# Attention phase: probability buffer merged into one in-place tile, value products batched per head, block schedule shifted

A Trainium2 kernel in raw Bass, reviewed for correctness before it was run.

## The reference

~~~python
import numpy as np
import jax
import jax.numpy as jnp
def _softmax(x, axis=-1):
    return jax.nn.softmax(x, axis=axis)
def _gelu(x):
    return jax.nn.gelu(x, approximate=True)
def _silu(x):
    return jax.nn.silu(x)
def _sigmoid(x):
    return jax.nn.sigmoid(x)
def _layernorm(x, axis=-1, eps=1e-05):
    m = jnp.mean(x, axis=axis, keepdims=True)
    v = jnp.var(x, axis=axis, keepdims=True)
    return (x - m) / jnp.sqrt(v + eps)
def _scatter_add(tgt, idx, src, axis=0):
    return tgt.at[idx].add(src)
def _segment_sum(src, seg, n):
    return jax.ops.segment_sum(src, seg, n)
kernel_name = 'mk_adj_preln_d4_adj_r2_de08dc'
def setup_inputs(seed: int=0):
    np.random.seed(seed)
    _w = jnp.asarray
    def _rec_inputs():
        import jax
        import jax.numpy as jnp
        _gk = jax.random.key(seed)
        x = -0.0003929 + 0.9999 * jax.random.normal(jax.random.fold_in(_gk, 1), (8, 1024, 256), jnp.float32)
        _a = jax.random.bernoulli(jax.random.fold_in(_gk, 2), 0.015625, (1024, 1024))
        _a = jnp.logical_or(_a, jnp.swapaxes(_a, -1, -2))
        _a = jnp.logical_or(_a, jnp.eye(1024, dtype=bool))
        _af = _a.astype(jnp.float32)
        _af = _af * jax.random.uniform(jax.random.fold_in(_gk, 3), (1024, 1024), jnp.float32, 0.05, 1)
        adj = _af
        return (x, adj)
    x, adj = _rec_inputs()
    def _L0_gnn_setup():
        import jax, jax.numpy as jnp
        import numpy as np
        B, N, D, O = (8, 2048, 256, 256)
        key = jax.random.key(seed)
        k1, k2, k3, k4 = jax.random.split(key, 4)
        x = jax.random.normal(k1, (B, N, D), dtype=jnp.float32)
        adj = jax.random.uniform(k2, (N, N), dtype=jnp.float32)
        weight = jax.random.normal(k3, (D, O), dtype=jnp.float32) * 0.02
        bias = jax.random.normal(k4, (O,), dtype=jnp.float32) * 0.02
        return {'x': x, 'adj': adj, 'weight': weight, 'bias': bias}
    _L0_gnn_all = _L0_gnn_setup()
    _L0_gnn_in = {k: v for k, v in _L0_gnn_all.items() if k in ('weight', 'bias')}
    del _L0_gnn_all
    def _L1_gnn_setup():
        import jax, jax.numpy as jnp
        import numpy as np
        B, N, F_IN, F_OUT = (16, 1024, 256, 256)
        key = jax.random.key(seed)
        k1, k2, k3 = jax.random.split(key, 3)
        x = jax.random.normal(k1, (B, N, F_IN), dtype=jnp.float32)
        adj = jax.random.uniform(k2, (N, N), dtype=jnp.float32)
        bound = np.sqrt(6.0 / F_OUT)
        weight = jax.random.uniform(k3, (F_IN, F_OUT), dtype=jnp.float32, minval=-bound, maxval=bound)
        bias = jnp.zeros((F_OUT,), dtype=jnp.float32)
        return {'x': x, 'adj': adj, 'weight': weight, 'bias': bias}
    _L1_gnn_all = _L1_gnn_setup()
    _L1_gnn_in = {k: v for k, v in _L1_gnn_all.items() if k in ('weight', 'bias')}
    del _L1_gnn_all
    def _L2_gnn_setup():
        import jax, jax.numpy as jnp
        import numpy as np
        B, N, D, H = (16, 1025, 256, 8)
        LN_EPS = 1e-05
        def _make_mask(key, n):
            n_proto = n - 1
            adj = jax.random.bernoulli(key, 0.03, (n_proto, n_proto)).astype(jnp.float32)
            adj = jnp.clip(adj + adj.T + jnp.eye(n_proto, dtype=jnp.float32), 0.0, 1.0)
            mask = jnp.zeros((n, n), dtype=jnp.float32)
            mask = mask.at[0, :].set(1.0).at[:, 0].set(1.0)
            mask = mask.at[1:, 1:].set(adj)
            return mask
        key = jax.random.key(seed)
        ks = jax.random.split(key, 7)
        s = 1.0 / np.sqrt(D)
        return {'x': jax.random.normal(ks[0], (B, N, D), dtype=jnp.float32), 'w_qkv': jax.random.uniform(ks[1], (D, 3 * D), dtype=jnp.float32, minval=-s, maxval=s), 'w_proj': jax.random.uniform(ks[2], (D, D), dtype=jnp.float32, minval=-s, maxval=s), 'b_proj': jnp.zeros((D,), dtype=jnp.float32), 'ln_gamma': jnp.ones((D,), dtype=jnp.float32), 'ln_beta': jnp.zeros((D,), dtype=jnp.float32), 'attn_mask': _make_mask(ks[3], N)}
    _L2_gnn_all = _L2_gnn_setup()
    _L2_gnn_in = {k: v for k, v in _L2_gnn_all.items() if k in ('w_qkv', 'w_proj', 'b_proj', 'ln_gamma', 'ln_beta')}
    del _L2_gnn_all
    def _L3_gnn_setup():
        import jax, jax.numpy as jnp
        import numpy as np
        B, N, D, H = (4, 1024, 256, 8)
        HD = D // H
        key = jax.random.key(seed)
        ks = jax.random.split(key, 10)
        x = jax.random.normal(ks[0], (B, N, D), dtype=jnp.float32)
        adj = (jax.random.uniform(ks[1], (N, N)) < 0.1).astype(jnp.float32)
        s = 1.0 / np.sqrt(D)
        Wq = jax.random.normal(ks[2], (D, D), dtype=jnp.float32) * s
        Wk = jax.random.normal(ks[3], (D, D), dtype=jnp.float32) * s
        Wv = jax.random.normal(ks[4], (D, D), dtype=jnp.float32) * s
        Wo = jax.random.normal(ks[5], (D, D), dtype=jnp.float32) * s
        bq = jnp.zeros((D,), jnp.float32)
        bk = jnp.zeros((D,), jnp.float32)
        bv = jnp.zeros((D,), jnp.float32)
        bo = jnp.zeros((D,), jnp.float32)
        return {'x': x, 'adj': adj, 'Wq': Wq, 'bq': bq, 'Wk': Wk, 'bk': bk, 'Wv': Wv, 'bv': bv, 'Wo': Wo, 'bo': bo}
    _L3_gnn_all = _L3_gnn_setup()
    _L3_gnn_in = {k: v for k, v in _L3_gnn_all.items() if k in ('Wq', 'bq', 'Wk', 'bk', 'Wv', 'bv', 'Wo', 'bo')}
    del _L3_gnn_all
    return {'x': x, 'adj': adj, 'L0_gnn_weight': _L0_gnn_in['weight'], 'L0_gnn_bias': _L0_gnn_in['bias'], 'L1_gnn_weight': _L1_gnn_in['weight'], 'L1_gnn_bias': _L1_gnn_in['bias'], 'L2_gnn_w_qkv': _L2_gnn_in['w_qkv'], 'L2_gnn_w_proj': _L2_gnn_in['w_proj'], 'L2_gnn_b_proj': _L2_gnn_in['b_proj'], 'L2_gnn_ln_gamma': _L2_gnn_in['ln_gamma'], 'L2_gnn_ln_beta': _L2_gnn_in['ln_beta'], 'L3_gnn_Wq': _L3_gnn_in['Wq'], 'L3_gnn_bq': _L3_gnn_in['bq'], 'L3_gnn_Wk': _L3_gnn_in['Wk'], 'L3_gnn_bk': _L3_gnn_in['bk'], 'L3_gnn_Wv': _L3_gnn_in['Wv'], 'L3_gnn_bv': _L3_gnn_in['bv'], 'L3_gnn_Wo': _L3_gnn_in['Wo'], 'L3_gnn_bo': _L3_gnn_in['bo']}
def reference(x, adj, L0_gnn_weight, L0_gnn_bias, L1_gnn_weight, L1_gnn_bias, L2_gnn_w_qkv, L2_gnn_w_proj, L2_gnn_b_proj, L2_gnn_ln_gamma, L2_gnn_ln_beta, L3_gnn_Wq, L3_gnn_bq, L3_gnn_Wk, L3_gnn_bk, L3_gnn_Wv, L3_gnn_bv, L3_gnn_Wo, L3_gnn_bo):
    import jax
    import jax.numpy as jnp
    def _L0_gnn_ref(x, adj, weight, bias):
        import jax, jax.numpy as jnp
        import numpy as np
        B, N, D, O = (8, 2048, 256, 256)
        y = jnp.einsum('nm,bmd->bnd', adj, x)
        out = jnp.einsum('bnd,do->bno', y, weight) + bias
        return out
    def _L1_gnn_ref(x, adj, weight, bias):
        import jax, jax.numpy as jnp
        import numpy as np
        B, N, F_IN, F_OUT = (16, 1024, 256, 256)
        deg = adj.sum(axis=1)
        deg_inv_sqrt = jnp.where(deg > 0, jax.lax.rsqrt(deg), 0.0)
        norm_adj = adj * deg_inv_sqrt[:, None] * deg_inv_sqrt[None, :]
        support = jnp.einsum('bni,io->bno', x, weight)
        output = jnp.einsum('nm,bmo->bno', norm_adj, support)
        return output + bias
    def _L2_gnn_ref(x, w_qkv, w_proj, b_proj, ln_gamma, ln_beta, attn_mask):
        import jax, jax.numpy as jnp
        import numpy as np
        B, N, D, H = (16, 1025, 256, 8)
        LN_EPS = 1e-05
        def _make_mask(key, n):
            n_proto = n - 1
            adj = jax.random.bernoulli(key, 0.03, (n_proto, n_proto)).astype(jnp.float32)
            adj = jnp.clip(adj + adj.T + jnp.eye(n_proto, dtype=jnp.float32), 0.0, 1.0)
            mask = jnp.zeros((n, n), dtype=jnp.float32)
            mask = mask.at[0, :].set(1.0).at[:, 0].set(1.0)
            mask = mask.at[1:, 1:].set(adj)
            return mask
        b, n, d = x.shape
        hd = d // H
        scale = hd ** (-0.5)
        qkv = (x @ w_qkv).reshape(b, n, 3, H, hd).transpose(2, 0, 3, 1, 4)
        q, k, v = (qkv[0], qkv[1], qkv[2])
        attn = jnp.einsum('bhnd,bhmd->bhnm', q, k) * scale
        attn = jnp.where(attn_mask[None, None] == 0, -jnp.inf, attn)
        attn = jax.nn.softmax(attn, axis=-1)
        o = jnp.einsum('bhnm,bhmd->bhnd', attn, v).transpose(0, 2, 1, 3).reshape(b, n, d)
        o = o @ w_proj + b_proj
        mu = jnp.mean(o, axis=-1, keepdims=True)
        var = jnp.mean(jnp.square(o - mu), axis=-1, keepdims=True)
        ln = (o - mu) * jax.lax.rsqrt(var + LN_EPS) * ln_gamma + ln_beta
        return o + ln
    def _L3_gnn_ref(x, adj, Wq, bq, Wk, bk, Wv, bv, Wo, bo):
        import jax, jax.numpy as jnp
        import numpy as np
        B, N, D, H = (4, 1024, 256, 8)
        HD = D // H
        b, n, d = x.shape
        q = (x @ Wq + bq).reshape(b, n, H, HD)
        k = (x @ Wk + bk).reshape(b, n, H, HD)
        v = (x @ Wv + bv).reshape(b, n, H, HD)
        scores = jnp.einsum('bqhd,bkhd->bhqk', q, k) / jnp.sqrt(jnp.float32(HD))
        scores = scores + (1.0 - adj)[None, None, :, :] * -1000000000.0
        attn = jax.nn.softmax(scores, axis=-1)
        out = jnp.einsum('bhqk,bkhd->bqhd', attn, v).reshape(b, n, d)
        return out @ Wo + bo
    h = jnp.maximum(_layernorm(x, axis=-1), 0.0)
    x = x + _L0_gnn_ref(h, adj, L0_gnn_weight, L0_gnn_bias)
    h = jnp.maximum(_layernorm(x, axis=-1), 0.0)
    x = x + _L1_gnn_ref(h, adj, L1_gnn_weight, L1_gnn_bias)
    h = jnp.maximum(_layernorm(x, axis=-1), 0.0)
    x = x + _L2_gnn_ref(h, L2_gnn_w_qkv, L2_gnn_w_proj, L2_gnn_b_proj, L2_gnn_ln_gamma, L2_gnn_ln_beta, adj)
    h = jnp.maximum(_layernorm(x, axis=-1), 0.0)
    x = x + _L3_gnn_ref(h, adj, L3_gnn_Wq, L3_gnn_bq, L3_gnn_Wk, L3_gnn_bk, L3_gnn_Wv, L3_gnn_bv, L3_gnn_Wo, L3_gnn_bo)
    return x
_drawn_inputs = setup_inputs
def setup_inputs(seed=0):
    import zlib
    import numpy as np
    out = dict(_drawn_inputs(seed))
    spreads = {'L1_gnn_bias': (0.0, 0.1),
     'L2_gnn_b_proj': (0.0, 0.1),
     'L2_gnn_ln_gamma': (1.0, 0.2),
     'L2_gnn_ln_beta': (0.0, 0.1),
     'L3_gnn_bq': (0.0, 0.1),
     'L3_gnn_bk': (0.0, 0.1),
     'L3_gnn_bv': (0.0, 0.282),
     'L3_gnn_bo': (0.0, 0.267)}
    factors = {'L0_gnn_bias': 8.0}
    for name, (base, spread) in spreads.items():
        noise = np.random.default_rng([zlib.crc32(name.encode()), seed]).standard_normal(out[name].shape)
        drawn = base * np.exp(spread * noise) if base else spread * noise
        out[name] = jnp.asarray(drawn.astype(out[name].dtype))
    for name, factor in factors.items():
        out[name] = (out[name] * factor).astype(out[name].dtype)
    return out
~~~

## The kernel before

This version passed the check below.

Parts that the change does not touch are left out, as marked.

~~~python
from contextlib import ExitStack
import concourse.bass as bass
from concourse import mybir
F32 = mybir.dt.float32
F32R = mybir.dt.float32r
ALU = mybir.AluOpType
ACT = mybir.ActivationFunctionType
AX_X = mybir.AxisListType.X
P = 128
EPS = 1e-5
HEADS = 8
BIG = 3.0e38
def wait_apart(eng, begun, sem, value):
    value = value if isinstance(value, int) else eng.to_reg(value)
    eng.wait_ge(begun, 1)
    eng.wait_ge(sem, value)
def make_identity(nc, pool, ident, made):
    nc.gpsimd.memset(ident[:], 0.0).then_inc(made, 1)
    pool.wait_ge(made, 1)
    nc.gpsimd.affine_select(out=ident[:], in_=ident[:], compare_op=ALU.not_equal, fill=1.0, base=0,
                            pattern=[[-1, P]], channel_multiplier=1).then_inc(made, 1)
def graph_phase(nc, a, x_mid, mask):
    B, N, D = a["x"].shape
    NT, DC = N // P, D // P
    HALF = N // 2
    HT = HALF // P
    SLOTS = 4
    ROUNDS = B // SLOTS
    YG = 2 * DC
    with ExitStack() as ctx:
        def sb(name, shape, dt=F32):
            return ctx.enter_context(nc.sbuf_tensor("g_" + name, shape, dt))
        def sem(name):
            return ctx.enter_context(nc.semaphore("g_" + name))
# ... lines 35 to 58 left out
        ps = [ctx.enter_context(nc.psum_tensor(f"g_ps{i}", [P, 512], F32)) for i in range(8)]
# ... lines 60 to 86 left out
        AT = 2 * NT
# ... lines 88 to 92 left out
        def _(sp):
            sp.dma_start(x_sb[0][:], x_rows(a["x"], 0)).then_inc(x_in[0], 16)
            for t in range(NT):
                sp.dma_start(mask[:, t, :], a["adj"][t * P:(t + 1) * P, :]).then_inc(adj_in[t // HT], 16)
            for layer, name in enumerate(("L0_gnn", "L1_gnn")):
                sp.dma_start(w_raw[:, layer], a[name + "_weight"].rearrange("(c p) o -> p c o", p=P)).then_inc(w_in, 16)
# ... lines 99 to 111 left out
        @block.tensor
        def _(pe):
            mm = nc.tensor.matmul
            pe.wait_ge(made, 2)
            for n in range(AT):
                m, nh = n % NT, n // NT
                pe.wait_ge(adj_in[nh], 16 * HT)
                if n >= 8:
                    pe.wait_ge(at_free, n - 7)
                for i in range(HT):
                    last = nc.tensor.transpose(ps[n % 8][:, i * P:(i + 1) * P],
# ... lines 123 to 129 left out
            def y_group(job, g, s):
                nh, c = g // DC, g % DC
                pe.wait_ge(y_free, 4 * job + g + 1)
                for m in range(NT):
                    stat = (h_hi[s][:, m, c * P:(c + 1) * P], h_lo[s][:, m, c * P:(c + 1) * P])
# ... lines 135 to 137 left out
            def w_blocks(job, layer, qs):
                for q in qs:
                    pe.wait_ge(y_free, 4 * job + DC * (q // 2 + 1) + 4)
                    pe.wait_ge(w_free, 4 * job + q + 1)
                    for i in range(2):
                        t = 2 * q + i
# ... lines 144 to 147 left out
                    last.then_inc(w_mm, 1)
            pe.wait_ge(at_free, AT)
            pe.wait_ge(w_split, 1)
            with pe.Fori(0, ROUNDS) as rnd:
                for m in range(8):
                    job = 8 * rnd + m
                    layer, _, s = job_of(m)
                    pe.wait_ge(h_done, job + 1)
                    y_group(job, 0, s)
                    if m > 0:
# ... lines 158 to 211 left out
        def _(dve):
# ... lines 213 to 250 left out
            def add_out(job, qs):
                layer, s, _ = job_of(job % 8)
                dve.wait_ge(xb_done, job + 1)
                for q in qs:
                    dve.wait_ge(w_mm, 4 * job + q + 1)
                    for i in range(2):
                        t = 2 * q + i
                        last = nc.vector.scalar_tensor_tensor(
                            out=x_sb[s][:, t, :], in0=w_ps[q][:, i * D:(i + 1) * D],
                            scalar=deg_is[:, t:t + 1] if layer else 1.0, in1=x_sb[s][:, t, :],
                            op0=ALU.mult, op1=ALU.add)
                    last.then_inc(w_free, 1)
            ln_stats(0)
            norm_split(0)
            for n in range(AT):
                m, nh = n % NT, n // NT
                dve.wait_ge(at_hi, n + 1)
                cols = slice(nh * HALF, (nh + 1) * HALF)
                nc.vector.tensor_tensor(adjT_lo[:, m, cols], ps[n % 8][:], adjT_hi[:, m, cols].bitcast(F32),
                                        op=ALU.subtract).then_inc(at_free, 1)
            dve.wait_ge(w_hi_done, 1)
            nc.vector.tensor_tensor(w_lo[:], w_raw[:], w_hi[:].bitcast(F32), op=ALU.subtract).then_inc(w_split, 1)
            for t in range(NT):
                nc.vector.memset(spare[:, t:t + 1], 0.0).then_inc(y_free if t < 4 else w_free, 1)
            jobs = 8 * ROUNDS
            for job in range(jobs):
# ... lines 277 to 286 left out
                y_lo(job, 3)
                if job % 8 == 7:
                    add_out(job, (2, 3))
                if job == 1:
                    dve.wait_ge(deg_done, NT)
                    for t in range(NT):
                        nc.vector.tensor_scalar(mask[:, t, :], mask[:, t, :], 0.0, BIG, ALU.is_equal, ALU.mult).then_inc(mask_done, 1)
            dve.wait_ge(mask_done, NT)
UNITS = 64
EARLY = [(5, ("norm", 3)), (6, ("turn", 0)), (8, ("out", 0)), (9, ("turn", 1)), (11, ("out", 1)),
         (12, ("turn", 2)), (14, ("out", 2)), (15, ("turn", 3)), (17, ("out", 3))]
MID = [(18, ("qk", 1, 0, 0)), (20, ("qk", 1, 1, 0)), (21, ("norm", 0)), (22, ("qk", 1, 0, 1)),
       (24, ("qk", 1, 1, 1)), (37, ("norm", 1)), (53, ("norm", 2))]
NEXT = [(38, ("h", 0, 0)), (39, ("h", 0, 1)), (40, ("h", 1, 0)), (41, ("h", 1, 1)),
        (43, ("v", 0)), (45, ("v", 1)), (46, ("v", 2)), (48, ("v", 3)),
        (50, ("qk", 0, 0, 0)), (51, ("qk", 0, 1, 0)), (54, ("qk", 0, 0, 1)), (55, ("qk", 0, 1, 1))]
PER_JOB = len(EARLY) + len(MID) + len(NEXT)
def blocks_of(first, core, more):
    table = sorted((EARLY if not first else []) + (MID if core else []) + (NEXT if more else []))
    skip = len(EARLY) if first else 0
    return {step: (skip + i, what) for i, (step, what) in enumerate(table)}
def attention_phase(nc, a, x_mid, x_mid2, out, mask):
    B, N, D = a["x"].shape
    NT, DC = N // P, D // P
    HD = D // HEADS
    HALF = N // 2
    HT = HALF // P
    JOBS = 2 * B
    SCALE = float(HD) ** -0.5
    GH = P // HD
    RING = 4
    XE = 3
    with ExitStack() as ctx:
        def sb(name, shape, dt=F32):
            return ctx.enter_context(nc.sbuf_tensor("t_" + name, shape, dt))
        def sem(name):
            return ctx.enter_context(nc.semaphore("t_" + name))
        def pb(name, width):
            return ctx.enter_context(nc.psum_tensor("t_" + name, [P, width], F32))
        ident = sb("ident", [P, P])
        w_hi = [sb(f"w_hi{i}", [P, DC, 4 * D], F32R) for i in range(2)]
        w_lo = [sb(f"w_lo{i}", [P, DC, 4 * D], F32R) for i in range(2)]
        b_qk = sb("b_qk", [P, 2, 2, 2])
        b_v = sb("b_v", [P, 1, D])
# ... lines 331 to 333 left out
        xa = sb("xa", [P, NT, D])
        hT_hi = sb("hT_hi", [P, DC, N], F32R)
        hT_lo = sb("hT_lo", [P, DC, N], F32R)
        st_hi = [sb(f"st_hi{i}", [P, N], F32R) for i in range(2)]
        st_lo = [sb(f"st_lo{i}", [P, N], F32R) for i in range(2)]
        q4 = [sb(f"q4_{i}", [P, N], F32R) for i in range(2)]
        k4 = [sb(f"k4_{i}", [P, N], F32R) for i in range(2)]
        v_sb = sb("v", [P, NT, D])
        T = [sb(f"T{i}", [P, N]) for i in range(RING)]
        PT = [sb(f"PT{i}", [P, 4, NT, P]) for i in range(2)]
        low = sb("low", [P, RING])
        rsum = sb("rsum", [P, UNITS])
        rinv = sb("rinv", [P, UNITS])
        ot_sb = sb("ot", [P, 512])
        o_sb = sb("o", [P, NT, D])
        oT_hi = sb("oT_hi", [P, 512], F32R)
        oT_lo = sb("oT_lo", [P, 512], F32R)
        xe = [sb(f"xe{i}", [P, 2, D]) for i in range(XE)]
        proj = [sb(f"proj{i}", [P, 2, D]) for i in range(2)]
# ... lines 353 to 363 left out
        pt_ps = [pb(f"pt_ps{i}", 512) for i in range(2)]
        ot_ps = pb("ot_ps", 512)
        g_ps = pb("g_ps", 512)
        made = sem("made")
# ... lines 368 to 386 left out
        tr_done = [sem(f"tr_done{i}") for i in range(2)]
        pt_done = [sem(f"pt_done{i}") for i in range(2)]
        av_done = sem("av_done")
        ot_done = sem("ot_done")
        rinv_done = sem("rinv_done")
        xe_in = [sem(f"xe_in{i}") for i in range(4)]
        v_moved = sem("v_moved")
        xe_biased = sem("xe_biased")
        x_stored = sem("x_stored")
# ... lines 396 to 405 left out
        FIRST_BLOCKS = len(NEXT)
        def block_at(job, k):
            return PER_JOB * job + FIRST_BLOCKS - len(EARLY) + k
        def jobs(eng, body):
            body(0, 0, None, 0)
            with eng.Fori(1, B - 1) as job:
                body(job, 0, 0, 0)
            body(B - 1, 0, 0, 1)
            body(B, 1, 0, 1)
            with eng.Fori(B + 1, JOBS - 1) as job:
                body(job, 1, 1, 1)
            body(JOBS - 1, 1, 1, None)
        def tail_block(k):
            return block_at(JOBS, k) - len(NEXT)
        def x_of(layer, batch):
            return (x_mid, x_mid2)[layer][batch]
        @block.sync
        def _(sp):
            sp.dma_start(xa[:], x_of(0, 0).rearrange("(t p) d -> p t d", p=P)).then_inc(xa_in, 16)
            raw = [PT[i][:].rearrange("p a b c -> p (a b c)")[:, 0:2 * 4 * D].rearrange("p (c o) -> p c o", c=DC)
                   for i in range(2)]
            sp.dma_start(raw[0][:, :, 0:3 * D], a["L2_gnn_w_qkv"].rearrange("(c p) o -> p c o", p=P)).then_inc(raw_in[0], 16)
            sp.dma_start(raw[0][:, :, 3 * D:], a["L2_gnn_w_proj"].rearrange("(c p) o -> p c o", p=P)).then_inc(raw_in[0], 16)
            for i, name in enumerate(("Wq", "Wk", "Wv", "Wo")):
                sp.dma_start(raw[1][:, :, i * D:(i + 1) * D],
                             a["L3_gnn_" + name].rearrange("(c p) o -> p c o", p=P)).then_inc(raw_in[1], 16)
            for dst, name in ((b_v, "L3_gnn_bv"), (b_out[0], "L2_gnn_b_proj"), (b_out[1], "L3_gnn_bo"),
                              (gamma, "L2_gnn_ln_gamma"), (beta, "L2_gnn_ln_beta")):
                sp.dma_start(dst[:, 0, :], a[name].partition_broadcast(P)).then_inc(bias_in, 16)
            for w, name in enumerate(("L3_gnn_bq", "L3_gnn_bk")):
                for g in range(2):
                    sp.dma_start(b_qk[:, 1, w, g:g + 1], a[name][g * P:(g + 1) * P].rearrange("(p o) -> p o", o=1)).then_inc(bias_in, 16)
            def load_head(job, h, slot_free, staged):
                s, rows = h % 2, slice((h % GH) * HD, (h % GH + 1) * HD)
                if slot_free is not None:
                    wait_apart(sp, raw_in[0], s_done, slot_free)
                if staged is not None:
                    sp.wait_ge(g_free, staged)
                for part in range(4):
                    dst = slice(part * HD, (part + 1) * HD)
                    sp.dma_start(q4[s][dst, :].bitcast(F32), (st_hi, st_lo)[part // 2][0][rows, :].bitcast(F32)).then_inc(head_in[s], 16)
                    sp.dma_start(k4[s][dst, :].bitcast(F32), (st_hi, st_lo)[part % 2][1][rows, :].bitcast(F32)).then_inc(head_in[s], 16)
# ... lines 448 to 451 left out
            def store(job, layer, p, n):
                batch = job - B * layer
                if layer == 0:
                    wait_apart(sp, raw_in[0], epi_done, 4 * job + p + 1)
                else:
                    wait_apart(sp, raw_in[0], g_free, n + 1)
                sp.dma_start((x_mid2, out)[layer][batch, 2 * p * P:2 * (p + 1) * P, :]
# ... lines 459 to 461 left out
            def body(job, layer, before, after):
                table = blocks_of(before is None, True, after is not None)
                at = {what: block_at(job, k) for k, what in table.values()}
                if before is not None:
                    for p in range(XE):
                        load_xe(job - 1, before, p)
                if after is not None:
                    wait_apart(sp, raw_in[0], v_moved, job + 1)
                    sp.dma_start(xa[:], x_of(after, job + 1 - B * after).rearrange("(t p) d -> p t d", p=P)).then_inc(xa_in, 16)
                load_head(job, 2, UNITS * job + 8, None)
                if before is not None:
                    store(job - 1, before, 0, at[("out", 0)])
                    after_store(job - 1, 0)
                    load_xe(job - 1, before, 3)
                load_head(job, 3, UNITS * job + 16, None)
                if before is not None:
                    store(job - 1, before, 1, at[("out", 1)])
                    store(job - 1, before, 2, at[("out", 2)])
                    store(job - 1, before, 3, at[("out", 3)])
                for h in range(4, HEADS):
                    load_head(job, h, UNITS * job + 8 * (h - 1), at[("qk", 1, 1, 1)] + 1 if h == 4 else None)
                if before is not None:
                    after_store(job - 1, 3)
                if after is not None:
                    load_head(job + 1, 0, UNITS * job + 56, at[("qk", 0, 1, 1)] + 1)
                    load_head(job + 1, 1, UNITS * job + 64, None)
            load_head(0, 0, None, FIRST_BLOCKS)
            load_head(0, 1, None, None)
            jobs(sp, body)
            table = blocks_of(False, False, False)
            at = {what: tail_block(k) for k, what in table.values()}
            for p in range(XE):
                load_xe(JOBS - 1, 1, p)
            for p in range(4):
                store(JOBS - 1, 1, p, at[("out", p)])
                if p == 0:
                    after_store(JOBS - 1, p)
# ... lines 499 to 501 left out
        def _(pe):
            mm = nc.tensor.matmul
            def split_product(dst, stat, mov, first, final):
                (s_hi, s_lo), (m_hi, m_lo) = stat, mov
                mm(dst, s_hi, m_hi, start=first, stop=False)
                mm(dst, s_hi, m_lo, start=False, stop=False)
                return mm(dst, s_lo, m_hi, start=False, stop=final)
            def scores(job, u, wait):
                job, u = (job + 1, u - UNITS) if u >= UNITS else (job, u)
                h, qt = u // NT, u % NT
                if qt == 0:
                    pe.wait_ge(head_in[h % 2], 128 * (4 * job + h // 2 + 1))
                if wait is not None:
                    pe.wait_ge(t_done, wait)
                for half in range(2):
                    cols = slice(half * HALF, (half + 1) * HALF)
                    last = mm(s_ps[u % 2][:, cols], q4[h % 2][:, qt * P:(qt + 1) * P], k4[h % 2][:, cols],
                              start=True, stop=True)
                last.then_inc(s_done, 1)
            def transposes(job, u):
                pe.wait_ge(p_done, UNITS * job + u + 1)
                for half in range(2):
                    pe.wait_ge(pt_done[half], UNITS * job + u + 1)
                    for i in range(HT):
                        kt = half * HT + i
                        last = nc.tensor.transpose(pt_ps[half][:, i * P:(i + 1) * P],
                                                   T[u % RING][:, kt * P:(kt + 1) * P], ident[:])
                    last.then_inc(tr_done[half], 1)
            def values(job, u):
                gr = u // 4 - 1 if u >= 4 else UNITS // 4 - 1
                h, col = gr // 2, gr % 4
                if u % 4 == 0:
                    pe.wait_ge(pt_done[0], UNITS * job + u + 1)
                    pe.wait_ge(pt_done[1], UNITS * job + u + 1)
                    if gr == UNITS // 8:
                        pe.wait_ge(v_moved, job + 1)
                    if col == 0:
                        pair_no = 4 * job + gr // 4 if u >= 4 else 4 * job - 1
                        if not (isinstance(job, int) and pair_no == 0):
                            pe.wait_ge(ot_done, pair_no)
                for kt in range(2 * (u % 4), 2 * (u % 4) + 2):
                    for j in range(4):
                        last = mm(ot_ps[j * HD:(j + 1) * HD, col * P:(col + 1) * P],
                                  v_sb[:, kt, h * HD:(h + 1) * HD], PT[gr % 2][:, j, kt, :],
                                  start=kt == 0, stop=kt == NT - 1)
                last.then_inc(av_done, 1)
            def one_block(n, what, layer, job_of_h):
                if not (isinstance(n, int) and n == 0):
                    pe.wait_ge(g_free, n)
                kind = what[0]
                if kind == "norm":
                    for i in range(4):
                        last = nc.tensor.transpose(g_ps[:, i * P:(i + 1) * P], ot_sb[:, i * P:(i + 1) * P], ident[:])
                elif kind == "turn":
                    for i in range(4):
                        t, c = 2 * what[1] + i // DC, i % DC
                        last = nc.tensor.transpose(g_ps[:, i * P:(i + 1) * P], o_sb[:, t, c * P:(c + 1) * P], ident[:])
                elif kind == "out":
                    for i in range(2):
                        for c in range(DC):
                            at = slice((DC * i + c) * P, (DC * i + c + 1) * P)
                            cols = slice(3 * D, 4 * D)
                            last = split_product(g_ps[:, i * D:(i + 1) * D], (oT_hi[:, at], oT_lo[:, at]),
                                                 (w_hi[layer][:, c, cols], w_lo[layer][:, c, cols]), c == 0, c == DC - 1)
                elif kind == "h":
                    c, nh = what[1:]
                    pe.wait_ge(hn_done, 8 * job_of_h + 4 * nh + 4)
                    for i in range(HT):
                        last = nc.tensor.transpose(g_ps[:, i * P:(i + 1) * P],
                                                   xa[:, nh * HT + i, c * P:(c + 1) * P], ident[:])
                elif kind == "qk":
                    g, w, nh = what[1:]
                    cols, toks = slice(w * D + g * P, w * D + (g + 1) * P), slice(nh * HALF, (nh + 1) * HALF)
                    for c in range(DC):
                        last = split_product(g_ps[:], (w_hi[layer][:, c, cols], w_lo[layer][:, c, cols]),
                                             (hT_hi[:, c, toks], hT_lo[:, c, toks]), c == 0, c == DC - 1)
                else:
                    cols = slice(2 * D, 3 * D)
                    for i in range(2):
                        toks = slice((2 * what[1] + i) * P, (2 * what[1] + i + 1) * P)
                        for c in range(DC):
                            last = split_product(g_ps[:, i * D:(i + 1) * D], (hT_hi[:, c, toks], hT_lo[:, c, toks]),
                                                 (w_hi[layer][:, c, cols], w_lo[layer][:, c, cols]), c == 0, c == DC - 1)
                last.then_inc(g_mm, 1)
            def body(job, layer, before, after):
                table = blocks_of(before is None, True, after is not None)
                for u in range(UNITS):
                    if u + 2 < UNITS or after is not None:
                        scores(job, u + 2, UNITS * job + u + 1)
                    if u in table:
                        k, what = table[u]
                        lay = before if (u, what) in EARLY else after if (u, what) in NEXT else layer
                        if what[0] == "norm":
                            pe.wait_ge(ot_done, 4 * job + what[1] + 1 if what[1] < 3 else 4 * job)
                        one_block(block_at(job, k), what, lay, job + 1)
                    transposes(job, u)
                    if u >= 4 or before is not None:
                        values(job, u)
            pe.wait_ge(made, 3)
            for n, (_, what) in enumerate(NEXT):
                if n == 4:
                    pe.wait_ge(w_split, 1)
                one_block(n, what, 0, 0)
            pe.wait_ge(w_split, 2)
            scores(0, 0, None)
            scores(0, 1, None)
            jobs(pe, body)
            for u in range(4):
                values(JOBS, u)
            for k, what in blocks_of(False, False, False).values():
                if what[0] == "norm":
                    pe.wait_ge(ot_done, 4 * JOBS)
                one_block(tail_block(k), what, 1, None)
        @block.scalar
        def _(act):
            copy = nc.scalar.activation
            def hi_part(n, what, layer, job):
                kind = what[0]
                if kind == "h":
                    c, nh = what[1:]
                    act.wait_ge(g_mm, n + 1)
                    copy(hT_hi[:, c, nh * HALF:(nh + 1) * HALF], g_ps[:], ACT.Relu).then_inc(h_hi_done, 1)
                elif kind == "qk":
                    g, w, nh = what[1:]
                    if not (g == 0 and isinstance(job, int) and job == 0):
                        for s in range(2):
                            act.wait_ge(head_in[s], 128 * (4 * job + 2 * g))
                    act.wait_ge(g_mm, n + 1)
                    copy(st_hi[w][:, nh * HALF:(nh + 1) * HALF], g_ps[:], ACT.Identity,
                         bias=b_qk[:, layer, w, g:g + 1]).then_inc(qk_hi_done, 1)
                elif kind == "turn":
                    act.wait_ge(g_mm, n + 1)
                    copy(oT_hi[:], g_ps[:], ACT.Copy).then_inc(oT_hi_done, 1)
            def exp(job, u):
                job, u = (job + 1, u - UNITS) if u >= UNITS else (job, u)
                act.wait_ge(t_done, UNITS * job + u + 1)
                nc.scalar.activation(T[u % RING][:], T[u % RING][:], ACT.Exp, bias=low[:, u % RING:u % RING + 1],
                                     scale=-1.0, accum_out=rsum[:, u:u + 1]).then_inc(p_done, 1)
            def copy_pt(job, u, half):
                act.wait_ge(tr_done[half], UNITS * job + u + 1)
                copy(PT[u // 4 % 2][:, u % 4, half * HT:(half + 1) * HT, :],
                     pt_ps[half][:].rearrange("p (k q) -> p k q", k=HT), ACT.Copy).then_inc(pt_done[half], 1)
            def copy_ot(after):
                act.wait_ge(av_done, after)
                copy(ot_sb[:], ot_ps[:], ACT.Copy).then_inc(ot_done, 1)
            def weights_hi(layer):
                act.wait_ge(raw_in[layer], (32, 64)[layer])
                raw = PT[layer][:].rearrange("p a b c -> p (a b c)")[:, 0:2 * 4 * D].rearrange("p (c o) -> p c o", c=DC)
                copy(w_hi[layer][:, :, 0:D], raw[:, :, 0:D], ACT.Copy, scale=-SCALE).then_inc(w_hi_done, 1)
                copy(w_hi[layer][:, :, D:], raw[:, :, D:], ACT.Copy).then_inc(w_hi_done, 1)
            weights_hi(0)
            act.wait_ge(bias_done, 2)
            for n, (_, what) in enumerate(NEXT):
                hi_part(n, what, 0, 0)
                if n == 3:
                    weights_hi(1)
            exp(0, 0)
            def body(job, layer, before, after):
                table = blocks_of(before is None, True, after is not None)
                for u in range(UNITS):
                    if u % 16 == 4 and (u >= 20 or before is not None):
                        copy_ot(UNITS * job + u - 4)
                    if u + 1 < UNITS or after is not None:
                        exp(job, u + 1)
                    if u in table:
                        k, what = table[u]
                        in_next = (u, what) in NEXT
                        hi_part(block_at(job, k), what, after if in_next else layer, job + 1 if in_next else job)
                    copy_pt(job, u, 0)
                    if u % 4 == 3:
                        copy_pt(job, u, 1)
            jobs(act, body)
            copy_ot(UNITS * JOBS)
            for k, what in blocks_of(False, False, False).values():
                hi_part(tail_block(k), what, 1, None)
        @block.vector
        def _(dve):
            def masked(job, u, layer):
                job, u = (job + 1, u - UNITS) if u >= UNITS else (job, u)
                qt = u % NT
                if layer == 1 and isinstance(job, int) and job == B:
                    dve.wait_ge(mask3_done, qt + 1)
                wait_apart(dve, made, s_done, UNITS * job + u + 1)
                nc.vector.tensor_tensor_reduce(out=T[u % RING][:], in0=s_ps[u % 2][:], in1=mask[:, qt, :],
                                               scale=1.0, scalar=3.4e38, op0=ALU.add, op1=ALU.min,
                                               accum_out=low[:, u % RING:u % RING + 1]).then_inc(t_done, 1)
            def finish_block(n, what, layer, job):
                kind = what[0]
                if kind == "h":
                    c, nh = what[1:]
                    cols = slice(nh * HALF, (nh + 1) * HALF)
                    dve.wait_ge(h_hi_done, 4 * job + 2 * c + nh + 1)
                    nc.vector.scalar_tensor_tensor(out=hT_lo[:, c, cols], in0=g_ps[:], scalar=0.0,
                                                   in1=hT_hi[:, c, cols].bitcast(F32),
                                                   op0=ALU.max, op1=ALU.subtract).then_inc(g_free, 1)
                elif kind == "qk":
                    g, w, nh = what[1:]
                    cols = slice(nh * HALF, (nh + 1) * HALF)
# ... lines 700 to 729 left out
                elif layer == 0:
# ... lines 731 to 741 left out
                    last.then_inc(mv2_done, 1)
                else:
                    p = what[1]
                    dve.wait_ge(xe_biased, 4 * job + p + 1)
                    dve.wait_ge(g_mm, n + 1)
                    nc.vector.tensor_tensor(xe[p % XE][:], g_ps[:].rearrange("p (t d) -> p t d", t=2),
                                            xe[p % XE][:], op=ALU.add).then_inc(g_free, 1)
            def add_ln(job, p):
                b = p % 2
                dve.wait_ge(rstd2_done, 4 * job + p + 1)
# ... lines 752 to 754 left out
                                                   in1=gamma[:, 0, :], op0=ALU.subtract, op1=ALU.mult).then_inc(ln2_part, 1)
                dve.wait_ge(ln2_part, 8 * job + 2 * p + 2)
                for i in range(2):
                    last = nc.vector.scalar_tensor_tensor(out=xe[p % XE][:, i, :], in0=proj[b][:, i, :],
                                                          scalar=rstd2[b][:, i:i + 1], in1=xe[p % XE][:, i, :],
                                                          op0=ALU.mult, op1=ALU.add)
                last.then_inc(epi_done, 1)
            def copy_pt(job, u):
                dve.wait_ge(tr_done[1], UNITS * job + u + 1)
                nc.vector.tensor_copy(PT[u // 4 % 2][:, u % 4, HT:, :],
                                      pt_ps[1][:].rearrange("p (k q) -> p k q", k=HT)).then_inc(pt_done[1], 1)
            def ln_stats(job, t):
                if t == 0:
                    dve.wait_ge(xa_in, 16 * job + 16)
                nc.vector.bn_stats(stats[:, t, :], xa[:, t, :]).then_inc(stat_done, 1)
            def ln_mean(job):
                wait_apart(dve, made, stat_done, 8 * job + 8)
                for t in range(NT):
                    last = nc.vector.bn_aggr(mv[:, t, :], stats[:, t, :])
                last.then_inc(mv_done, 1)
            def norm(job, t):
                if t == 0:
                    wait_apart(dve, made, ln_chain, 2 * job + 2)
                nc.vector.tensor_scalar(xa[:, t, :], xa[:, t, :], mv[:, t, 0:1], rstd[:, t:t + 1],
                                        ALU.subtract, ALU.mult).then_inc(hn_done, 1)
            def weights_lo(layer):
                raw = PT[layer][:].rearrange("p a b c -> p (a b c)")[:, 0:2 * 4 * D].rearrange("p (c o) -> p c o", c=DC)
                dve.wait_ge(w_hi_done, 2 * layer + 2)
                nc.vector.scalar_tensor_tensor(out=w_lo[layer][:, :, 0:D], in0=raw[:, :, 0:D], scalar=-SCALE,
                                               in1=w_hi[layer][:, :, 0:D].bitcast(F32), op0=ALU.mult, op1=ALU.subtract)
                nc.vector.tensor_tensor(w_lo[layer][:, :, D:], raw[:, :, D:], w_hi[layer][:, :, D:].bitcast(F32),
                                        op=ALU.subtract).then_inc(w_split, 1)
            for t in range(NT):
                ln_stats(0, t)
            ln_mean(0)
            weights_lo(0)
            for t in range(NT):
                norm(0, t)
            dve.wait_ge(bias_done, 2)
            for n, (_, what) in enumerate(NEXT):
                finish_block(n, what, 0, 0)
                if n == 7:
                    weights_lo(1)
            for half in range(2):
                nc.vector.memset(spare[:, half:half + 1], 0.0).then_inc(pt_done[half], 1)
            masked(0, 0, 0)
            masked(0, 1, 0)
            def body(job, layer, before, after):
                table = blocks_of(before is None, True, after is not None)
                for u in range(UNITS):
                    if u + 2 < UNITS or after is not None:
                        masked(job, u + 2, layer if u + 2 < UNITS else after)
                    if u in table:
                        k, what = table[u]
                        early, in_next = (u, what) in EARLY, (u, what) in NEXT
                        finish_block(block_at(job, k), what, before if early else after if in_next else layer,
                                     job - 1 if early else job + 1 if in_next else job)
                    if u % 4 != 3:
                        copy_pt(job, u)
                    if before == 0 and (u - 2, ("out", (u - 10) // 3)) in EARLY:
                        add_ln(job - 1, (u - 10) // 3)
                    if after is not None:
                        if 25 <= u < 25 + NT:
                            ln_stats(job + 1, u - 25)
                        if u == 25 + NT:
                            ln_mean(job + 1)
                        if 34 <= u < 38:
                            norm(job + 1, 2 * (u - 34))
                            norm(job + 1, 2 * (u - 34) + 1)
            jobs(dve, body)
            for k, what in blocks_of(False, False, False).values():
                finish_block(tail_block(k), what, 1, JOBS - 1)
        @block.gpsimd
        def _(pool):
# ... lines 829 to 839 left out
            def move_v(job):
                wait_apart(pool, made, g_free, FIRST_BLOCKS if isinstance(job, int) and job == 0 else block_at(job, 0))
                if not (isinstance(job, int) and job == 0):
                    wait_apart(pool, made, av_done, UNITS * job)
                nc.gpsimd.tensor_copy(v_sb[:, :, P:2 * P], xa[:, :, 0:P]).then_inc(v_moved, 1)
            def bias_xe(job, layer, p):
                pool.wait_ge(xe_in[p], 16 * (job + 1))
# ... lines 847 to 872 left out
            row_scale(0)
            def body(job, layer, before, after):
                move_v(job)
                if before is not None:
# ... lines 877 to 883 left out
def build_program(nc, a, out):
    N = a["adj"].shape[0]
    B, _, D = a["x"].shape
    x_mid = nc.dram_tensor("x_after_graph_layers", (B, N, D), F32, kind="Internal").ap()
    x_mid2 = nc.dram_tensor("x_after_layer_2", (B, N, D), F32, kind="Internal").ap()
    with nc.sbuf_tensor("mask", [P, N // P, N], F32) as mask:
        graph_phase(nc, a, x_mid, mask)
        attention_phase(nc, a, x_mid, x_mid2, out, mask)
_INS = ["x", "adj", "L0_gnn_weight", "L0_gnn_bias", "L1_gnn_weight", "L1_gnn_bias", "L2_gnn_w_qkv",
        "L2_gnn_w_proj", "L2_gnn_b_proj", "L2_gnn_ln_gamma", "L2_gnn_ln_beta", "L3_gnn_Wq", "L3_gnn_bq",
        "L3_gnn_Wk", "L3_gnn_bk", "L3_gnn_Wv", "L3_gnn_bv", "L3_gnn_Wo", "L3_gnn_bo"]
def kernel(**inputs):
# ... lines 896 to 901 left out
    for name in _INS:
        arr = _np.ascontiguousarray(inputs[name])
        arrays["in_" + name] = arr
        aps[name] = nc.dram_tensor("in_" + name, arr.shape, _mybir.dt.from_np(arr.dtype), kind="ExternalInput").ap()
    out = nc.dram_tensor("out", inputs["x"].shape, _mybir.dt.float32, kind="ExternalOutput").ap()
# ... lines 907 to 910 left out
~~~

## The change

The two four-tile probability buffers become one `PT` tile of 8×8 blocks. Even heads store it as [query, key] and odd heads as [key, query], so each step frees exactly the row or column of blocks that the next head's tile fills. The value product then runs one key tile per step over all eight query tiles, with four 256-column matmuls in place of eight 128-column ones. It trails the scores by a whole head, so the output copies, the `EARLY`/`MID` blocks and the head-4 load move to match.

~~~diff
--- before.py
+++ after.py
@@ -292,15 +292,15 @@
                     for t in range(NT):
                         nc.vector.tensor_scalar(mask[:, t, :], mask[:, t, :], 0.0, BIG, ALU.is_equal, ALU.mult).then_inc(mask_done, 1)
             dve.wait_ge(mask_done, NT)
 UNITS = 64
-EARLY = [(5, ("norm", 3)), (6, ("turn", 0)), (8, ("out", 0)), (9, ("turn", 1)), (11, ("out", 1)),
-         (12, ("turn", 2)), (14, ("out", 2)), (15, ("turn", 3)), (17, ("out", 3))]
-MID = [(18, ("qk", 1, 0, 0)), (20, ("qk", 1, 1, 0)), (21, ("norm", 0)), (22, ("qk", 1, 0, 1)),
-       (24, ("qk", 1, 1, 1)), (37, ("norm", 1)), (53, ("norm", 2))]
+EARLY = [(9, ("norm", 3)), (10, ("turn", 0)), (12, ("out", 0)), (13, ("turn", 1)), (15, ("out", 1)),
+         (16, ("turn", 2)), (18, ("out", 2)), (19, ("turn", 3)), (21, ("out", 3))]
+MID = [(17, ("qk", 1, 0, 0)), (20, ("qk", 1, 1, 0)), (22, ("qk", 1, 0, 1)), (23, ("qk", 1, 1, 1)),
+       (25, ("norm", 0)), (42, ("norm", 1)), (57, ("norm", 2))]
 NEXT = [(38, ("h", 0, 0)), (39, ("h", 0, 1)), (40, ("h", 1, 0)), (41, ("h", 1, 1)),
         (43, ("v", 0)), (45, ("v", 1)), (46, ("v", 2)), (48, ("v", 3)),
-        (50, ("qk", 0, 0, 0)), (51, ("qk", 0, 1, 0)), (54, ("qk", 0, 0, 1)), (55, ("qk", 0, 1, 1))]
+        (50, ("qk", 0, 0, 0)), (52, ("qk", 0, 1, 0)), (54, ("qk", 0, 0, 1)), (55, ("qk", 0, 1, 1))]
 PER_JOB = len(EARLY) + len(MID) + len(NEXT)
 def blocks_of(first, core, more):
     table = sorted((EARLY if not first else []) + (MID if core else []) + (NEXT if more else []))
     skip = len(EARLY) if first else 0
@@ -339,9 +339,9 @@
         q4 = [sb(f"q4_{i}", [P, N], F32R) for i in range(2)]
         k4 = [sb(f"k4_{i}", [P, N], F32R) for i in range(2)]
         v_sb = sb("v", [P, NT, D])
         T = [sb(f"T{i}", [P, N]) for i in range(RING)]
-        PT = [sb(f"PT{i}", [P, 4, NT, P]) for i in range(2)]
+        PT = sb("PT", [P, NT, NT, P])
         low = sb("low", [P, RING])
         rsum = sb("rsum", [P, UNITS])
         rinv = sb("rinv", [P, UNITS])
         ot_sb = sb("ot", [P, 512])
@@ -416,15 +416,21 @@
                 body(job, 1, 1, 1)
             body(JOBS - 1, 1, 1, None)
         def tail_block(k):
             return block_at(JOBS, k) - len(NEXT)
+        def raw_weights(layer):
+            width = DC * 4 * D
+            return PT[:].rearrange("p a b c -> p (a b c)")[:, layer * width:(layer + 1) * width]\
+                .rearrange("p (c o) -> p c o", c=DC)
+        def pt_of(u, half):
+            qt, keys = u % NT, slice(half * HT, (half + 1) * HT)
+            return PT[:, qt, keys, :] if u // NT % 2 == 0 else PT[:, keys, qt, :]
         def x_of(layer, batch):
             return (x_mid, x_mid2)[layer][batch]
         @block.sync
         def _(sp):
             sp.dma_start(xa[:], x_of(0, 0).rearrange("(t p) d -> p t d", p=P)).then_inc(xa_in, 16)
-            raw = [PT[i][:].rearrange("p a b c -> p (a b c)")[:, 0:2 * 4 * D].rearrange("p (c o) -> p c o", c=DC)
-                   for i in range(2)]
+            raw = [raw_weights(i) for i in range(2)]
             sp.dma_start(raw[0][:, :, 0:3 * D], a["L2_gnn_w_qkv"].rearrange("(c p) o -> p c o", p=P)).then_inc(raw_in[0], 16)
             sp.dma_start(raw[0][:, :, 3 * D:], a["L2_gnn_w_proj"].rearrange("(c p) o -> p c o", p=P)).then_inc(raw_in[0], 16)
             for i, name in enumerate(("Wq", "Wk", "Wv", "Wo")):
                 sp.dma_start(raw[1][:, :, i * D:(i + 1) * D],
@@ -476,11 +482,13 @@
                 load_head(job, 3, UNITS * job + 16, None)
                 if before is not None:
                     store(job - 1, before, 1, at[("out", 1)])
                     store(job - 1, before, 2, at[("out", 2)])
+                load_head(job, 4, UNITS * job + 8 * 3, at[("qk", 1, 1, 1)] + 1)
+                if before is not None:
                     store(job - 1, before, 3, at[("out", 3)])
-                for h in range(4, HEADS):
-                    load_head(job, h, UNITS * job + 8 * (h - 1), at[("qk", 1, 1, 1)] + 1 if h == 4 else None)
+                for h in range(5, HEADS):
+                    load_head(job, h, UNITS * job + 8 * (h - 1), None)
                 if before is not None:
                     after_store(job - 1, 3)
                 if after is not None:
                     load_head(job + 1, 0, UNITS * job + 56, at[("qk", 0, 1, 1)] + 1)
@@ -527,24 +535,19 @@
                         last = nc.tensor.transpose(pt_ps[half][:, i * P:(i + 1) * P],
                                                    T[u % RING][:, kt * P:(kt + 1) * P], ident[:])
                     last.then_inc(tr_done[half], 1)
             def values(job, u):
-                gr = u // 4 - 1 if u >= 4 else UNITS // 4 - 1
-                h, col = gr // 2, gr % 4
-                if u % 4 == 0:
-                    pe.wait_ge(pt_done[0], UNITS * job + u + 1)
-                    pe.wait_ge(pt_done[1], UNITS * job + u + 1)
-                    if gr == UNITS // 8:
-                        pe.wait_ge(v_moved, job + 1)
-                    if col == 0:
-                        pair_no = 4 * job + gr // 4 if u >= 4 else 4 * job - 1
-                        if not (isinstance(job, int) and pair_no == 0):
-                            pe.wait_ge(ot_done, pair_no)
-                for kt in range(2 * (u % 4), 2 * (u % 4) + 2):
-                    for j in range(4):
-                        last = mm(ot_ps[j * HD:(j + 1) * HD, col * P:(col + 1) * P],
-                                  v_sb[:, kt, h * HD:(h + 1) * HD], PT[gr % 2][:, j, kt, :],
-                                  start=kt == 0, stop=kt == NT - 1)
+                h, kt = u // NT - 1 if u >= NT else HEADS - 1, u % NT
+                if kt % HT == 0:
+                    pe.wait_ge(pt_done[kt // HT], UNITS * job + u - kt + 1)
+                if kt == 0 and h == HEADS // 2:
+                    pe.wait_ge(v_moved, job + 1)
+                if kt == 0 and h % 2 == 0 and not (isinstance(job, int) and job == 0 and h == 0):
+                    pe.wait_ge(ot_done, 4 * job + h // 2)
+                for j in range(HT):
+                    probs = PT[:, j:NT:HT, kt, :] if h % 2 == 0 else PT[:, kt, j:NT:HT, :]
+                    last = mm(ot_ps[j * HD:(j + 1) * HD, h % 2 * 2 * P:(h % 2 + 1) * 2 * P],
+                              v_sb[:, kt, h * HD:(h + 1) * HD], probs, start=kt == 0, stop=kt == NT - 1)
                 last.then_inc(av_done, 1)
             def one_block(n, what, layer, job_of_h):
                 if not (isinstance(n, int) and n == 0):
                     pe.wait_ge(g_free, n)
@@ -593,11 +596,11 @@
                         lay = before if (u, what) in EARLY else after if (u, what) in NEXT else layer
                         if what[0] == "norm":
                             pe.wait_ge(ot_done, 4 * job + what[1] + 1 if what[1] < 3 else 4 * job)
                         one_block(block_at(job, k), what, lay, job + 1)
+                    if u >= NT or before is not None:
+                        values(job, u)
                     transposes(job, u)
-                    if u >= 4 or before is not None:
-                        values(job, u)
             pe.wait_ge(made, 3)
             for n, (_, what) in enumerate(NEXT):
                 if n == 4:
                     pe.wait_ge(w_split, 1)
@@ -605,9 +608,9 @@
             pe.wait_ge(w_split, 2)
             scores(0, 0, None)
             scores(0, 1, None)
             jobs(pe, body)
-            for u in range(4):
+            for u in range(NT):
                 values(JOBS, u)
             for k, what in blocks_of(False, False, False).values():
                 if what[0] == "norm":
                     pe.wait_ge(ot_done, 4 * JOBS)
@@ -638,16 +641,16 @@
                 nc.scalar.activation(T[u % RING][:], T[u % RING][:], ACT.Exp, bias=low[:, u % RING:u % RING + 1],
                                      scale=-1.0, accum_out=rsum[:, u:u + 1]).then_inc(p_done, 1)
             def copy_pt(job, u, half):
                 act.wait_ge(tr_done[half], UNITS * job + u + 1)
-                copy(PT[u // 4 % 2][:, u % 4, half * HT:(half + 1) * HT, :],
+                copy(pt_of(u, half),
                      pt_ps[half][:].rearrange("p (k q) -> p k q", k=HT), ACT.Copy).then_inc(pt_done[half], 1)
             def copy_ot(after):
                 act.wait_ge(av_done, after)
                 copy(ot_sb[:], ot_ps[:], ACT.Copy).then_inc(ot_done, 1)
             def weights_hi(layer):
                 act.wait_ge(raw_in[layer], (32, 64)[layer])
-                raw = PT[layer][:].rearrange("p a b c -> p (a b c)")[:, 0:2 * 4 * D].rearrange("p (c o) -> p c o", c=DC)
+                raw = raw_weights(layer)
                 copy(w_hi[layer][:, :, 0:D], raw[:, :, 0:D], ACT.Copy, scale=-SCALE).then_inc(w_hi_done, 1)
                 copy(w_hi[layer][:, :, D:], raw[:, :, D:], ACT.Copy).then_inc(w_hi_done, 1)
             weights_hi(0)
             act.wait_ge(bias_done, 2)
@@ -658,10 +661,10 @@
             exp(0, 0)
             def body(job, layer, before, after):
                 table = blocks_of(before is None, True, after is not None)
                 for u in range(UNITS):
-                    if u % 16 == 4 and (u >= 20 or before is not None):
-                        copy_ot(UNITS * job + u - 4)
+                    if u % 16 == 8 and (u >= 24 or before is not None):
+                        copy_ot(UNITS * job + u - NT)
                     if u + 1 < UNITS or after is not None:
                         exp(job, u + 1)
                     if u in table:
                         k, what = table[u]
@@ -760,9 +763,9 @@
                                                           op0=ALU.mult, op1=ALU.add)
                 last.then_inc(epi_done, 1)
             def copy_pt(job, u):
                 dve.wait_ge(tr_done[1], UNITS * job + u + 1)
-                nc.vector.tensor_copy(PT[u // 4 % 2][:, u % 4, HT:, :],
+                nc.vector.tensor_copy(pt_of(u, 1),
                                       pt_ps[1][:].rearrange("p (k q) -> p k q", k=HT)).then_inc(pt_done[1], 1)
             def ln_stats(job, t):
                 if t == 0:
                     dve.wait_ge(xa_in, 16 * job + 16)
@@ -777,9 +780,9 @@
                     wait_apart(dve, made, ln_chain, 2 * job + 2)
                 nc.vector.tensor_scalar(xa[:, t, :], xa[:, t, :], mv[:, t, 0:1], rstd[:, t:t + 1],
                                         ALU.subtract, ALU.mult).then_inc(hn_done, 1)
             def weights_lo(layer):
-                raw = PT[layer][:].rearrange("p a b c -> p (a b c)")[:, 0:2 * 4 * D].rearrange("p (c o) -> p c o", c=DC)
+                raw = raw_weights(layer)
                 dve.wait_ge(w_hi_done, 2 * layer + 2)
                 nc.vector.scalar_tensor_tensor(out=w_lo[layer][:, :, 0:D], in0=raw[:, :, 0:D], scalar=-SCALE,
                                                in1=w_hi[layer][:, :, 0:D].bitcast(F32), op0=ALU.mult, op1=ALU.subtract)
                 nc.vector.tensor_tensor(w_lo[layer][:, :, D:], raw[:, :, D:], w_hi[layer][:, :, D:].bitcast(F32),
@@ -810,10 +813,11 @@
                         finish_block(block_at(job, k), what, before if early else after if in_next else layer,
                                      job - 1 if early else job + 1 if in_next else job)
                     if u % 4 != 3:
                         copy_pt(job, u)
-                    if before == 0 and (u - 2, ("out", (u - 10) // 3)) in EARLY:
-                        add_ln(job - 1, (u - 10) // 3)
+                    for p in range(4):
+                        if before == 0 and (u - 2, ("out", p)) in EARLY:
+                            add_ln(job - 1, p)
                     if after is not None:
                         if 25 <= u < 25 + NT:
                             ln_stats(job + 1, u - 25)
                         if u == 25 + NT:
~~~

## The check

The check is the build for the chip, then a run in the instruction-level simulator with its race detector on. The run must end, and the outputs must be finite and agree with the reference within bounds. The ways it can end:

A. it passes
B. a data race: two accesses to the same memory (SBUF, PSUM or DRAM) that nothing orders, a PSUM bank conflict among them
C. a semaphore race: a wait that different increments can meet, or an increment or clear that is not ordered with a wait and can change what the wait sees
D. deadlock or hang: instructions wait on each other for ever, whether the build finds the cycle, the simulator stops, or the run times out
E. NaN or inf turns up in an output or on the way
F. wrong values: finite, but they differ from the reference by more than the check allows
G. a read of memory that was never written or still holds another tile's data, or an access out of bounds
H. the build refuses the kernel: no space, an operand or instruction that the hardware rules do not allow, or a check of the builder such as low-precision accumulation
I. the chip stops the program with an error

## The review, before the run

**PT reuse (highest risk).** At step u, `values` reads key tile kt = u%8 of the previous head.
- For an even head that is `PT[:, j:NT:HT, kt, :]` over j, which is column kt. The next, odd head then writes `PT[:, keys, qt, :]` with qt = kt, the same eight blocks. The odd-to-even case mirrors this with rows.
- HEADS is even, so the parity holds across jobs: head 7 is [key, query] and head 0 refills rows.
- The write follows the read because `values` now stands before `transposes`. Both copiers wait on `tr_done`, which comes from a later PE instruction. The Trainium skill's TensorE page says matmuls complete in program order, and the old double buffer relied on the same link.
- Copies of unit u may overlap `values(u+1)`, but those touch different blocks.

**Fresh data.** `pt_done[half]` starts at 1 and gains 1 per unit. The wait `UNITS * job + u - kt + 1` therefore means every unit of the finished head. Half 0 is waited at kt=0 and half 1 at kt=4. `pt_done[1]` has two incrementing engines, but `transposes` waits for each copy before the next, so the increments are serial.

**av_done and ot_done.** Job 0 gives 56 increments, each later job 64, and the tail 8. After step u the count is 64·job+u−7.
- `copy_ot(UNITS * job + u - NT)` at u=24 needs 64·job+16, reached at step 23 (head 1, kt 7). Steps 40, 56 and 8 agree, and the tail reaches 64·JOBS exactly.
- PE waits `4 * job + h // 2` at u=8, 24, 40, 56. ACT's copy is the first thing in its same step and needs only PE's previous step, so there is no cycle.

**ot_ps.** Head h, query tile j+4i lands at partition 32j, column (2(h%2)+i)·128, the same layout as before, so `norm` is unaffected. The Trainium skill's PSUM page gives the zero region as bank × quadrant. Each quadrant has one open group at a time, and an odd head starts only after the even head's kt=7.

**ot_sb.** The norms run at 9, 25, 42, 57, and each copy follows the previous norm's transposes through `av_done`.

**Block table.** All 28 steps are distinct. With interleaving, qk100 has k=6, between turn 2 and out 2. The first job skips 9, giving n=12 for qk100 and ending at 30; job 1 starts at 31. The tail holds only `EARLY`, k=0..8. Order within each kind is unchanged, so per-kind counts still match. `oT_hi`/`oT_lo` survive qk100, since turn 3 comes after out 2. `o_sb` is overwritten at 25, after turn 3 at 19.

**Heads and SP order.** ACT at step 17 waits for head 3. SP issues that load after store 0, which for layer 0 needs `add_ln` at DVE step 14, and after `s_done` from PE step 13. Nothing there depends on ACT step 17. The head-4 load waits for qk111 (step 23), and its scores come at PE step 30. Store 3 after it needs only step 23.

**v_sb.** The first half is rewritten from step 43, and head 3's products end at 39. `move_v` waits `av_done` 64·job, now PE step 7, and head 4 waits `v_moved` at u=40. Head 2's load follows the xa load, well before PE step 14.

**Raw weights.** They take elements 0:2048 and 2048:4096 of 8192. PE waits `w_split` 2 before any score, so no copy overwrites them early. SBUF size stays 32 KiB per partition.

**DVE.** `add_ln` runs at 14, 17, 20, 23, each before `proj` of the same parity is rewritten (18, 21).

**Numerics.** Key tiles accumulate in the same 0..7 order, in fp32.

**Least trust.** The moving operand `PT[:, j:NT:HT, kt, :]` is [128, 2, 128] against a flat [32, 256] output. Every stepped slice has two entries (3:8:4 gives 3 and 7), and the strides are 4096 or 512 elements. Only a strict builder shape check would object. The omitted Pool lines are the other unseen part, though they keep their order.

Chances: A 86%, B 4%, C 1%, D 3%, E 0.5%, F 2%, G 0.5%, H 2.5%, I 0.5%.

Forecast: A.

## The result

The version passed the check.

## Which parts matter

Each of these was run through the same check:

- the change without its part at lines 480 to 599 (from `store(job - 1, before, 3, at[("out", 3)])`) of the kernel before: was refused by the build ("IndexError: too many indices for AP: access pattern is 3-dimensional, but 4 were indexed /   line 614, in _: jobs(pe, body) /   line 410, in jobs: body(0, 0, None, 0)")

## Why

The check passed. The orderings below come from reading the code, and no run isolates any of them.

**In-place `PT`.** At step u, `values` reads key tile kt = u % 8 of the previous head.
- After an even head it reads `PT[:, j:NT:HT, kt, :]`, which over four j is column kt. The odd head's copy of unit u fills `PT[:, keys, qt, :]` with qt = kt, the same column. The opposite parity does this with rows.
- `values(job, u)` now stands before `transposes(job, u)` on PE. Both copiers wait on `tr_done`, which the later transposes raise, so the reads come first. With the old order a copy could overwrite blocks that `values(u)` had yet to read (not run).

**Head boundary.** At kt = 0, `values` reads blocks that the last unit of the finished head has only just produced. The preceding `transposes` waited for `pt_done` only up to the unit before that one.
- So `pe.wait_ge(pt_done[kt // HT], UNITS * job + u - kt + 1)` for half 0 carries the ordering. At u = 16 in job 0 it asks for 17: the initial 1 plus units 0 to 15.
- Inside the jobs, the half-1 wait at kt = 4 asks for the value that `transposes` at the kt = 0 step already waited for; the tail runs no `transposes`, so there that wait carries the ordering itself.

**Output copy against schedule.** After PE step u, `av_done` stands at 64·job + u − 7. ACT's `copy_ot(UNITS * job + u - NT)` at u = 24 needs 64·job + 16, which PE step 23 supplies. Steps 8, 40 and 56 match in the same way.
- The norms had to move with it. Had `norm 3` stayed at step 5, PE would wait there for `ot_done` 4·job. ACT raises that at its step 8, after `av_done` reaches 64·job, which PE supplies only in step 7, later in PE's own order. PE and ACT would then wait for each other (not run).
- The old places 21, 37 and 53 of the other norms precede the copies at 24, 40 and 56 and would stop in the same way (not run).

**`add_ln` trigger.** The outs now sit at 12, 15, 18 and 21. The old test with `(u - 10) // 3` would match none of them: at u = 14 it looks for `("out", 1)` at 12. `epi_done` would never rise, and SP would wait for ever in the layer-0 `store` (not run). The loop over p finds all four, at 14, 17, 20 and 23.

**Layout and sums.** Query tile j + 4i of head h lands in quadrant j at column block 2(h % 2) + i, as before. A slice `2j:2j + 2` would have swapped query tiles and given wrong values (not run). Key tiles still accumulate from 0 to 7, with one open group per quadrant.

**Block numbers.** `blocks_of` sorts the interleaved tables, and SP, PE, ACT and DVE take their numbers inside a job from it. Job 0 ends at 30, job 1 starts at 31 and the tail at 439.

**Raw weights.** They occupy elements 0 to 4095 of `PT`. PE's `pe.wait_ge(w_split, 2)` before the first scores keeps every probability copy behind the last raw read.

**What the run with a part left out shows.** Without the part at lines 480 to 599 the build stops with "IndexError: too many indices for AP: access pattern is 3-dimensional, but 4 were indexed". The old `PT[gr % 2][:, j, kt, :]` cannot index the merged tile. That proves only that the reader must change with the tile's shape. The same part holds the swapped PE order and the earlier head-4 load, so neither is tested alone. The load order looks like a matter of delay, since store 3 waits on nothing later than step 23.

The left-out lines, among them most of the Pool block, stay unread.

## On a chip

In-place reuse on a chip rests on `tr_done` also standing for the finished reads of the earlier `values` matmuls. The Trainium skill's TensorE page supports this by stating that matmuls start and complete in program order. Whether the new schedule is faster on a chip rests on nothing shown.

## The review in hindsight

The forecast was right. The deciding step was the block-by-block match of the read column or row with the one the next head fills, joined to "because `values` now stands before `transposes`". The counts for `av_done` and `ot_done` closed the deadlock question for the output copies.

One sentence is too broad: "Copies of unit u may overlap `values(u+1)`, but those touch different blocks." At a head boundary they share blocks. The half-0 copy of unit 15 writes block (0, 7), and `values` at u = 16 reads row 0, including that block. Only the `pt_done[0]` wait at kt = 0 separates them. The review's next item names that wait, so the conclusion stands, but the exception deserved a line.

The place it trusted least, the two-entry stepped moving operand against a flat output, was accepted by the build and gave right values.

## What to carry to other kernels

When a double buffer becomes one tile reused in place, list for each step the blocks read and the blocks written next, and check that the read is finished, and not merely issued, when the semaphore that releases the writer is raised. Treat the boundary between two rounds separately, because there the first read can need the newest write. When a consumer moves later, check, and where needed move, every step that waits on its result and every test that encodes the old step numbers, and recount the semaphore at each one.
